# Table-driven step order for the attention loop on four engines, with the softmax denominator, reciprocal, moments and transpose chunks split into separate steps

A Trainium2 kernel in raw Bass, reviewed for correctness before it was run.

## The reference

~~~python
import numpy as np
import jax
import jax.numpy as jnp
def _softmax(x, axis=-1):
    return jax.nn.softmax(x, axis=axis)
def _gelu(x):
    return jax.nn.gelu(x, approximate=True)
def _silu(x):
    return jax.nn.silu(x)
def _sigmoid(x):
    return jax.nn.sigmoid(x)
def _layernorm(x, axis=-1, eps=1e-05):
    m = jnp.mean(x, axis=axis, keepdims=True)
    v = jnp.var(x, axis=axis, keepdims=True)
    return (x - m) / jnp.sqrt(v + eps)
def _scatter_add(tgt, idx, src, axis=0):
    return tgt.at[idx].add(src)
def _segment_sum(src, seg, n):
    return jax.ops.segment_sum(src, seg, n)
kernel_name = 'mk_xattn_ffn_d1_seqx_r8_02cea0'
def setup_inputs(seed: int=0):
    np.random.seed(seed)
    _w = jnp.asarray
    def _rec_inputs():
        import jax
        import jax.numpy as jnp
        _rk = jax.random.key(seed)
        x = -0.0003929 + 0.9999 * jax.random.normal(jax.random.fold_in(_rk, 1), (32, 56, 128), jnp.float32)
        _lenS = 56 - jax.random.randint(jax.random.fold_in(_rk, 7), (32,), 0, max(1, 56 // 4) + 1, jnp.int32)
        _lenS2 = 1500 - jax.random.randint(jax.random.fold_in(_rk, 8), (32,), 0, max(1, 1500 // 4) + 1, jnp.int32)
        _ctx_1024P = jax.random.normal(jax.random.fold_in(_rk, 11), (32, 16, 128), jnp.float32)
        _ctx_1024c = jax.random.dirichlet(jax.random.fold_in(_rk, 511), 0.3 * jnp.ones((16,), jnp.float32), (32, 1500))
        _ctx_1024t = jnp.einsum('bsk,bkd->bsd', _ctx_1024c, _ctx_1024P)
        _ctx_1024t = _ctx_1024t * jax.lax.rsqrt(jnp.mean(jnp.square(_ctx_1024t)) + 1e-12) * 0.953939
        ctx_1024 = 2.81802e-05 + 1.00001 * (_ctx_1024t + 0.3 * jax.random.normal(jax.random.fold_in(_rk, 611), (32, 1500, 128), jnp.float32))
        return (x, ctx_1024)
    x, ctx_1024 = _rec_inputs()
    def _L0_xattn_setup():
        import jax, jax.numpy as jnp
        import numpy as np
        B, S, C = (8, 256, 128)
        key = jax.random.key(seed)
        ks = jax.random.split(key, 9)
        scale = 1.0 / np.sqrt(C)
        return {'x1': jax.random.normal(ks[0], (B, S, C), jnp.float32), 'x2': jax.random.normal(ks[1], (B, S, C), jnp.float32), 'x3': jax.random.normal(ks[2], (B, S, C), jnp.float32), 'Wq': jax.random.normal(ks[3], (C, C), jnp.float32) * scale, 'bq': jax.random.normal(ks[4], (C,), jnp.float32) * scale, 'Wk': jax.random.normal(ks[5], (C, C), jnp.float32) * scale, 'bk': jax.random.normal(ks[6], (C,), jnp.float32) * scale, 'Wv': jax.random.normal(ks[7], (C, C), jnp.float32) * scale, 'bv': jax.random.normal(ks[8], (C,), jnp.float32) * scale}
    _L0_xattn_all = _L0_xattn_setup()
    _L0_xattn_in = {k: v for k, v in _L0_xattn_all.items() if k in ('Wq', 'bq', 'Wk', 'bk', 'Wv', 'bv')}
    del _L0_xattn_all
    def _L0_ffn_setup():
        import jax, jax.numpy as jnp
        import numpy as np
        B, T, DIM = (2, 256, 128)
        H, DH, E, K = (16, 64, 8, 2)
        key = jax.random.key(seed)
        ks = jax.random.split(key, 7)
        s = 0.02
        return {'x': jax.random.normal(ks[0], (B, T, DIM), jnp.float32), 'Wq': jax.random.normal(ks[1], (H, DH, DIM), jnp.float32) * s, 'Wk': jax.random.normal(ks[2], (H, DH, DIM), jnp.float32) * s, 'Wv': jax.random.normal(ks[3], (E, DH, DIM), jnp.float32) * s, 'Ws': jax.random.normal(ks[4], (H, E, DIM), jnp.float32) * s, 'Wd': jax.random.normal(ks[5], (H, E, DIM), jnp.float32) * s, 'Wo': jax.random.normal(ks[6], (E, DIM, DH), jnp.float32) * s}
    _L0_ffn_all = _L0_ffn_setup()
    _L0_ffn_in = {k: v for k, v in _L0_ffn_all.items() if k in ('Wq', 'Wk', 'Wv', 'Ws', 'Wd', 'Wo')}
    del _L0_ffn_all
    return {'x': x, 'ctx_1024': ctx_1024, 'L0_xattn_Wq': _L0_xattn_in['Wq'], 'L0_xattn_bq': _L0_xattn_in['bq'], 'L0_xattn_Wk': _L0_xattn_in['Wk'], 'L0_xattn_bk': _L0_xattn_in['bk'], 'L0_xattn_Wv': _L0_xattn_in['Wv'], 'L0_xattn_bv': _L0_xattn_in['bv'], 'L0_ffn_Wq': _L0_ffn_in['Wq'], 'L0_ffn_Wk': _L0_ffn_in['Wk'], 'L0_ffn_Wv': _L0_ffn_in['Wv'], 'L0_ffn_Ws': _L0_ffn_in['Ws'], 'L0_ffn_Wd': _L0_ffn_in['Wd'], 'L0_ffn_Wo': _L0_ffn_in['Wo']}
def reference(x, ctx_1024, L0_xattn_Wq, L0_xattn_bq, L0_xattn_Wk, L0_xattn_bk, L0_xattn_Wv, L0_xattn_bv, L0_ffn_Wq, L0_ffn_Wk, L0_ffn_Wv, L0_ffn_Ws, L0_ffn_Wd, L0_ffn_Wo):
    import jax
    import jax.numpy as jnp
    def _L0_xattn_ref(x1, x2, x3, Wq, bq, Wk, bk, Wv, bv):
        import jax, jax.numpy as jnp
        import numpy as np
        B, S, C = (8, 256, 128)
        q = jnp.einsum('bsc,dc->bsd', x1, Wq) + bq
        k = jnp.einsum('bsc,dc->bsd', x2, Wk) + bk
        v = jnp.einsum('bsc,dc->bsd', x3, Wv) + bv
        scores = jnp.einsum('bqd,bkd->bqk', q, k)
        attn = jax.nn.softmax(scores, axis=-1)
        return jnp.einsum('bqk,bkd->bqd', attn, v)
    def _L0_ffn_ref(x, Wq, Wk, Wv, Ws, Wd, Wo):
        import jax, jax.numpy as jnp
        import numpy as np
        B, T, DIM = (2, 256, 128)
        H, DH, E, K = (16, 64, 8, 2)
        scale = DH ** (-0.5)
        q = jnp.einsum('btc,hdc->bhtd', x, Wq)
        k = jnp.einsum('btc,hdc->bhtd', x, Wk)
        gate_v = jnp.einsum('btc,hec->bthe', x, Ws)
        w, sel = jax.lax.top_k(gate_v, K)
        wsig = jax.nn.sigmoid(w)
        oh = jax.nn.one_hot(sel, E, dtype=x.dtype)
        mix_v = jnp.einsum('bthk,bthke->bthe', wsig, oh)
        proj_v = jnp.einsum('btc,edc->bted', x, Wv)
        v = jnp.einsum('bthe,bted->bhtd', mix_v, proj_v)
        scores = jnp.einsum('bhid,bhjd->bhij', q * scale, k)
        probs = jax.nn.softmax(scores, axis=-1)
        attn = jnp.einsum('bhij,bhjd->bihd', probs, v)
        gate_o = jnp.einsum('btc,hec->bthe', x, Wd)
        _, sel_o = jax.lax.top_k(gate_o, K)
        mask_o = jax.nn.one_hot(sel_o, E, dtype=x.dtype).sum(axis=3)
        res = jnp.einsum('bthe,bthd,efd->bthf', mask_o, attn, Wo)
        return res.sum(axis=2)
    x = x + _L0_xattn_ref(_layernorm(x, axis=-1), ctx_1024, ctx_1024, L0_xattn_Wq, L0_xattn_bq, L0_xattn_Wk, L0_xattn_bk, L0_xattn_Wv, L0_xattn_bv)
    x = x + _L0_ffn_ref(_layernorm(x, axis=-1), L0_ffn_Wq, L0_ffn_Wk, L0_ffn_Wv, L0_ffn_Ws, L0_ffn_Wd, L0_ffn_Wo)
    return x
_drawn_inputs = setup_inputs
def setup_inputs(seed=0):
    import zlib
    import numpy as np
    out = dict(_drawn_inputs(seed))
    spreads = {}
    factors = {'L0_xattn_bk': 8.0, 'L0_ffn_Wq': 8.0, 'L0_ffn_Wk': 8.0, 'L0_ffn_Ws': 3.12}
    for name, (base, spread) in spreads.items():
        noise = np.random.default_rng([zlib.crc32(name.encode()), seed]).standard_normal(out[name].shape)
        drawn = base * np.exp(spread * noise) if base else spread * noise
        out[name] = jnp.asarray(drawn.astype(out[name].dtype))
    for name, factor in factors.items():
        out[name] = (out[name] * factor).astype(out[name].dtype)
    return out
~~~

## The kernel before

This version passed the check below.

Parts that the change does not touch are left out, as marked.

~~~python
from contextlib import ExitStack
import concourse.bass as bass
from concourse import mybir
F32 = mybir.dt.float32
F16 = mybir.dt.float16
BF16 = mybir.dt.bfloat16
ALU = mybir.AluOpType
ACT = mybir.ActivationFunctionType
AX = mybir.AxisListType
P = 128
BANK = 512
def xattn_ffn(
    nc: bass.Bass,
    x: bass.AP,
    ctx: bass.AP,
    wq: bass.AP,
    bq: bass.AP,
    wk: bass.AP,
    bk: bass.AP,
    wv: bass.AP,
    bv: bass.AP,
    fwq: bass.AP,
    fwk: bass.AP,
    fwv: bass.AP,
    fws: bass.AP,
    fwd: bass.AP,
    fwo: bass.AP,
    out: bass.AP,
):
    B, S, C = x.shape
    L = ctx.shape[1]
    H, DH, _ = fwq.shape
    E = fwv.shape[0]
    assert C == P and S == 56 and H == 16 and DH == 64 and E == 8
    NP = B // 2
    SLOT = 64
    HALF = S // 2
    TK = -(-L // P)
    RPP = L // P
    REST = L - RPP * P
    DUP = P - REST
    EPS = 1e-5
    SCALE = float(DH) ** -0.5
    HG = H // 4
    NQ = 4
# ... lines 46 to 49 left out
    with es:
        def sb(name, shape, dt=F32):
            return es.enter_context(nc.sbuf_tensor(name, shape, dt))
        def sem(name):
            return es.enter_context(nc.semaphore(name))
        ps = es.enter_context(nc.psum_tensor("ps", [P, 8, BANK], F32))
        ident = sb("ident", [P, P])
        ident16 = sb("ident16", [P, P], F16)
        diag_q = sb("diag_q", [P, S])
        ones16 = sb("ones16", [P, 1], F16)
        rows_of = sb("rows_of", [P, 2, P], BF16)
        diag_h = sb("diag_h", [P, HALF, H])
# ... lines 62 to 83 left out
        cq = sb("cq", [P, NP])
        ctxf_all = sb("ctxf_all", [P, 4 * TK * C])
        ctxf = [ctxf_all[:, TK * C * k:TK * C * (k + 1)] for k in range(4)]
        nat = [sb(f"nat{k}", [P, 2, TK * C], F16) for k in range(4)]
        ctxT = [sb(f"ctxT{b}", [P, 2 * TK * P], F16) for b in range(2)]
        qk_cur = [sb(f"qk_cur{s}", [P, 2, 2 * S], F16) for s in range(2)]
        tmax = sb("tmax", [P, 2, SLOT])
        m_q = sb("m_q", [P, 1])
        nshift = sb("nshift", [P, 1])
        dg = sb("dg", [P, 2, S], BF16)
        pf = [sb(f"pf{b}", [P, TK, S]) for b in range(2)]
        p16 = sb("p16", [P, 2, TK, 2, SLOT], F16)
        rden = sb("rden", [P, 1])
        aoT = sb("aoT", [P, 2, SLOT])
# ... lines 98 to 131 left out
        n_dv, n_dm, n_pj = NQ * 2 * HALF * H, NQ * HG * HALF * E // 2, NQ * 2 * DH
        assert n_dv + n_dm + n_pj <= 4 * TK * C
        dv = ctxf_all[:, 0:n_dv].rearrange("p (k t h) -> p k t h", k=NQ * 2, h=H)
        dm = ctxf_all[:, n_dv:n_dv + n_dm].bitcast(F16).rearrange("p (k t e) -> p k t e", k=NQ * HG, e=E)
# ... lines 136 to 148 left out
        d_w = sem("d_w")
        d_fw = sem("d_fw")
        d_ctx = [sem(f"d_ctx{k}") for k in range(4)]
        d_out = sem("d_out")
        c_zero = sem("c_zero")
        c_id = sem("c_id")
        c_dve = sem("c_dve")
        ln = sem("ln")
        ln_sqrt = sem("ln_sqrt")
        su_pe = sem("su_pe")
        su_act = sem("su_act")
        su_dve = sem("su_dve")
        qkc = sem("qkc")
        nathi = sem("nathi")
        natlo = sem("natlo")
        natlo2 = sem("natlo2")
        tfull = sem("tfull")
        tev_d = sem("tev_d")
        tev_a = sem("tev_a")
        st_done = sem("st_done")
        tmx = sem("tmx")
        tmT = sem("tmT")
        mred = sem("mred")
        nsh = sem("nsh")
        dghi = sem("dghi")
        dgr = sem("dgr")
        shd = sem("shd")
        expd = sem("expd")
        plo = sem("plo")
        pvd = sem("pvd")
        rdn = sem("rdn")
        aor = sem("aor")
        prj = sem("prj")
        x2d = sem("x2d")
        bsd = sem("bsd")
        mvd = sem("mvd")
        mvc = sem("mvc")
        x2c = sem("x2c")
        l2a = sem("l2a")
        l2b = sem("l2b")
        l2c = sem("l2c")
        f_xn = sem("f_xn")
        f_xnT = sem("f_xnT")
        f_xnTe = sem("f_xnTe")
        f_g = sem("f_g")
        f_ge = sem("f_ge")
        f_th = sem("f_th")
        f_pj = sem("f_pj")
        f_pje = sem("f_pje")
        f_z1 = sem("f_z1")
        f_z2 = sem("f_z2")
        f_z1e = sem("f_z1e")
        f_z2e = sem("f_z2e")
        f_s = sem("f_s")
        f_mx = sem("f_mx")
        f_sub = sem("f_sub")
        f_e = sem("f_e")
        f_rs = sem("f_rs")
        f_ri = sem("f_ri")
        f_top = sem("f_top")
        f_mo = sem("f_mo")
# ... lines 210 to 230 left out
        def after(eng, s, value):
            if not isinstance(value, int) or value > 0:
                eng.wait_ge(s, value)
        NW, NFW = 6, 7
        NG = 4
        GW = B * S // NG
        SU_QV, SU_G, SU_V, SU_O, SU_M, SU_X = 1, 2, 3, 4, 5, 6
        block = es.enter_context(nc.Block())
        @block.sync
        def _(sp):
# ... lines 241 to 247 left out
            def load(k, n):
                sp.dma_start(ctxf[k][:, 0:RPP * C], ctx[n, 0:RPP * P, :].rearrange("(p r) c -> p (r c)", r=RPP)).then_inc(d_ctx[k], 16)
                sp.dma_start(ctxf[k][0:REST, RPP * C:], ctx[n, RPP * P:L, :]).then_inc(d_ctx[k], 16)
                sp.dma_start(ctxf[k][REST:P, RPP * C:], ctx[n, L - DUP:L, :]).then_inc(d_ctx[k], 16)
            for dst, src in (
                (fwq_nat[:, :, :], fwq.rearrange("(k h) d c -> (h d) k c", h=2)),
# ... lines 254 to 263 left out
            def loads(i):
                for k in range(4):
                    n = 4 * i + k
                    after(sp, nathi, n - 3)
                    after(sp, natlo, n - 3)
                    after(sp, natlo2, n - 3)
                    sp_load(k, n)
            def sp_load(k, n):
                flat = ctx.rearrange("n l c -> (n l) c")
                sp.dma_start(ctxf[k][:, 0:RPP * C],
                             flat[bass.ds(n * L, RPP * P), :].rearrange("(p r) c -> p (r c)", r=RPP)).then_inc(d_ctx[k], 16)
                sp.dma_start(ctxf[k][0:REST, RPP * C:], flat[bass.ds(n * L + RPP * P, REST), :]).then_inc(d_ctx[k], 16)
                sp.dma_start(ctxf[k][REST:P, RPP * C:], flat[bass.ds(n * L + L - DUP, DUP), :]).then_inc(d_ctx[k], 16)
            with sp.Fori(1, NP // 2) as i:
                loads(i)
# ... lines 279 to 285 left out
        def _(pool):
# ... lines 287 to 292 left out
            pool.memset(tmax[:, :, :], 0.0).then_inc(c_zero, 1)
            pool.memset(p16[:, 0, :, :, :], 1.0).then_inc(c_zero, 1)
            pool.memset(p16[:, 1, :, :, :], 0.0).then_inc(c_zero, 1)
            pool.memset(aoT[:, :, :], 0.0).then_inc(c_zero, 1)
            pool.memset(rows_of[:, :, :], 0.0).then_inc(c_zero, 1)
            pool.memset(ones16[:, :], 1.0).then_inc(c_zero, 1)
            pool.wait_ge(c_zero, 8)
            for b in range(2):
                pool.memset(rows_of[SLOT * b:SLOT * b + SLOT, b, :], -1.0).then_inc(c_zero, 1)
            pool.wait_ge(c_zero, 10)
            for e in range(E):
                pool.memset(rank[:, :, e], float(E - e)).then_inc(c_zero, 1)
            pool.memset(e_sb[:, :, :, :], 0.0).then_inc(c_zero, 1)
            pool.memset(vT[:, :, :, :], 0.0).then_inc(c_zero, 1)
            pool.memset(aT[:, :, :, :], 0.0).then_inc(c_zero, 1)
            pool.memset(xnT[:, :], 0.0).then_inc(c_zero, 1)
            def low_rows(n, k):
                after(pool, nathi, n + 1)
                pool.tensor_tensor(nat[k][:, 1, 8 * C:], ctxf[k][:, 8 * C:], nat[k][:, 0, 8 * C:], ALU.subtract).then_inc(natlo2, 1)
            def low_probs(n, b):
                after(pool, expd, 2 * n + 2)
                after(pool, pvd, n - 1)
                pool.tensor_tensor(p16[:, 1, :, b, 0:S], pf[b][:, :, :], p16[:, 0, :, b, 0:S], ALU.subtract).then_inc(plo, 1)
            def keep(pair):
                after(pool, x2d, pair + 1)
                pool.tensor_copy(x2_all[:, bass.ds(pair * C, C)], x2_cur[:, :]).then_inc(x2c, 1)
            def queries(pair, s):
                after(pool, st_done, 2 * pair - 2)
                pool.tensor_copy(qk_cur[s][:, :, :], qk_all[:, :, bass.ds(pair * (2 * S), 2 * S)]).then_inc(qkc, 1)
            def steps(i):
                for s in range(2):
                    pair = 2 * i + s
                    n = 2 * pair
                    if not (isinstance(pair, int) and pair == NP - 1):
                        low_rows(n + 2, (2 * s + 2) % 4)
                        queries(pair + 1, 1 - s)
                        low_rows(n + 3, (2 * s + 3) % 4)
                    low_probs(n, 0)
                    low_probs(n + 1, 1)
                    if not (isinstance(pair, int) and pair == 0):
                        keep(pair - 1)
            low_rows(0, 0)
            low_rows(1, 1)
            pool.wait_ge(su_dve, 3 + NG)
            queries(0, 0)
            steps(0)
            with pool.Fori(1, NP // 2 - 1) as i:
                steps(i)
            steps(NP // 2 - 1)
            keep(NP - 1)
            def masks(i):
                after(pool, f_mo, i + 1)
                after(pool, f_a, i)
                pool.tensor_tensor(dm[:, :, :, :], chosen[:, NQ * HG:, :].unsqueeze(2).broadcast_to((P, NQ * HG, HALF, E)),
                                   diag_e[:, :, :].unsqueeze(1).broadcast_to((P, NQ * HG, HALF, E)), ALU.mult).then_inc(f_dm, 1)
            pool.wait_ge(c_dve, 11)
            pool.wait_ge(mvd, NP)
            masks(0)
            with pool.Fori(1, NP) as i:
                masks(i)
        @block.scalar
        def _(act):
            act.wait_ge(su_pe, SU_QV)
            act.copy(wqT[:, :], ps[:, 0, 0:P])
            act.copy(wvT[:, :], ps[:, 0, P:2 * P]).then_inc(su_act, 1)
            act.wait_ge(ln, 4)
            act.sqrt(st_std[:, :], st_ve[:, :]).then_inc(ln_sqrt, 1)
            act.wait_ge(su_pe, SU_G)
            for g in range(2):
                last = act.copy(wg[:, :, g, :, :].rearrange("p a b e -> p b a e"),
                                ps[:, 1, P * g:P * g + P].rearrange("p (b a e) -> p b a e", b=HG, a=4))
            last.then_inc(su_act, 1)
            act.wait_ge(su_pe, SU_V)
            act.copy(fwvT[:, :, :], ps[:, 2, :].rearrange("p (e d) -> p e d", e=E)).then_inc(su_act, 1)
            act.wait_ge(su_pe, SU_O)
            act.copy(wo2[:, :, :], ps[:, 3:5, :].rearrange("p a (e f) -> p (a e) f", f=C)).then_inc(su_act, 1)
            act.wait_ge(su_pe, SU_M)
            mT_v = mT[:, :, :].rearrange("p (a k h) c -> p h a k c", a=2, h=2)
            for n, (h2, a) in enumerate(((0, 0), (0, 1), (1, 0), (1, 1))):
                last = act.mul(mT_v[:, h2, a, :, :], ps[:, (5, 6, 7, 0)[n], :].rearrange("p (k c) -> p k c", c=C), SCALE)
            last.then_inc(su_act, 1)
            for g in range(NG):
                act.wait_ge(su_pe, SU_X + g)
                act.copy(xn1T[:, GW * g:GW * (g + 1)].rearrange("p (n t) -> p n t", t=S),
                         ps[:, 1 + g, :].rearrange("p (n t) -> p n t", t=SLOT)[:, :, 0:S]).then_inc(su_act, 1)
            for g in range(NG):
                act.wait_ge(su_pe, SU_X + NG + g)
                act.wait_ge(c_zero, 2)
                act.activation(qT[:, 8 * g:8 * g + 8, 0:S], ps[:, (5, 6, 7, 0)[g], 0:GW].rearrange("p (n t) -> p n t", t=S),
                               ACT.Identity, bias=bq_col[:, 0:1]).then_inc(su_act, 1)
            for g in range(NG):
                act.wait_ge(su_pe, SU_X + 2 * NG + g)
                act.copy(qk_all[:, 0, GW * g:GW * (g + 1)], ps[:, 1 + g, 0:GW]).then_inc(su_act, 1)
            def split_hi(n, k, turn):
                act.wait_ge(d_ctx[k], 48 * (turn + 1))
                after(act, pvd, n - 3)
                act.copy(nat[k][:, 0, :], ctxf[k][:, :]).then_inc(nathi, 1)
            def t_evac(n, b):
                after(act, tfull, 3 * n + 2)
                after(act, st_done, n - 1)
                act.copy(ctxT[b][:, 8 * P:16 * P], ps[:, (3 * b + 1) % 2, :].bitcast(F16)).then_inc(tev_a, 1)
            def exps(n, b):
                after(act, shd, n + 1)
                after(act, pvd, n - 1)
                act.activation(p16[:, 0, :, b, 0:S].rearrange("p (a t) q -> p a t q", a=2),
                               ps[:, 2 + 2 * b:4 + 2 * b, 0:6 * S].rearrange("p a (t q) -> p a t q", t=6), ACT.Exp).then_inc(expd, 1)
                act.activation(pf[b][:, :, :].rearrange("p (a t) q -> p a (t q)", a=2),
                               ps[:, 2 + 2 * b:4 + 2 * b, 0:6 * S], ACT.Exp).then_inc(expd, 1)
            def steps(i):
                for s in range(2):
                    pair = 2 * i + s
                    n = 2 * pair
                    more = not (isinstance(pair, int) and pair == NP - 1)
                    if more:
                        split_hi(n + 2, (2 * s + 2) % 4, i + s)
                        split_hi(n + 3, (2 * s + 3) % 4, i + s)
                    exps(n, 0)
                    if more:
                        t_evac(n + 2, 0)
                    exps(n + 1, 1)
                    if more:
                        t_evac(n + 3, 1)
            split_hi(0, 0, 0)
            split_hi(1, 1, 0)
            t_evac(0, 0)
            t_evac(1, 1)
            act.wait_ge(c_zero, 5)
            steps(0)
            with act.Fori(1, NP // 2 - 1) as i:
                steps(i)
            steps(NP // 2 - 1)
            act.wait_ge(l2a, 1)
            act.sqrt(st_std[:, :], st_ve[:, :]).then_inc(l2b, 1)
            def xnT_evac(i):
                after(act, f_xnT, i + 1)
                after(act, f_s, i)
                act.copy(xnT[:, 0:2 * S].rearrange("p (b t) -> p b t", b=2),
                         ps[:, 2, 0:P].rearrange("p (b t) -> p b t", b=2)[:, :, 0:S]).then_inc(f_xnTe, 1)
            def gates_out(i):
                after(act, f_g, i + 1)
                after(act, f_top, i)
                act.copy(g_sb[:, :, :].rearrange("p (g q n) e -> p q g (n e)", g=2, q=NQ),
                         ps[:, 2, 0:2 * P].rearrange("p (q g m) -> p q g m", q=NQ, g=2)).then_inc(f_ge, 1)
                act.wait_ge(f_ge, i + 1)
                after(act, f_sg, i)
                act.activation(th[:, :, :], g_sb[:, 0:16, :], ACT.Tanh, scale=0.5).then_inc(f_th, 1)
            def iteration(i, front=True, back=True, nxt=True):
                if back:
                    after(act, f_vt, i)
                    after(act, f_vv, i - 1)
                    act.copy(vT[:, :, :, 0:S].rearrange("p h b t -> p b t h"),
                             ps[:, 6:8, 0:8 * S].rearrange("p b (t h) -> p b t h", h=8)).then_inc(f_vte, 1)
# ... lines 445 to 491 left out
        def _(dve):
            v3 = lambda t: t[:, :].rearrange("p (n c) -> p n c", c=C)
            wide = lambda t: t[:, :].unsqueeze(2).broadcast_to((P, NP, C))
            dve.wait_ge(c_id, 2)
            dve.tensor_copy(ident16[:, :], ident[:, :]).then_inc(c_dve, 1)
# ... lines 497 to 516 left out
            for q in range(4):
                r = slice(32 * q, 32 * q + 32)
                cut = ident[r, 32 * q:32 * q + HALF].unsqueeze(2)
                dve.tensor_copy(diag_h[r, :, :], cut.broadcast_to((32, HALF, H))).then_inc(c_dve, 1)
# ... lines 521 to 526 left out
            dve.tensor_copy(cq[:, :], ps[:, 5, 0:NP]).then_inc(su_dve, 1)
            def split_lo(n, k):
                after(dve, nathi, n + 1)
                dve.tensor_tensor(nat[k][:, 1, 0:8 * C], ctxf[k][:, 0:8 * C], nat[k][:, 0, 0:8 * C],
                                  ALU.subtract).then_inc(natlo, 1)
            def t_evac(n, b, c):
                after(dve, tfull, 3 * n + c + 1)
                after(dve, st_done, n - 1)
                dve.tensor_copy(ctxT[b][:, 8 * P * c:8 * P * (c + 1)], ps[:, (3 * b + c) % 2, :].bitcast(F16)).then_inc(tev_d, 1)
            def tile_max(n, pair, b):
                after(dve, st_done, n + 1)
                after(dve, tmT, pair)
                dve.tensor_reduce(tmax[:, b, 0:S], ps[:, 2 + 2 * b:4 + 2 * b, 0:6 * S].rearrange("p a (t q) -> p q a t", t=6),
                                  AX.XY, ALU.max).then_inc(tmx, 1)
            def shifts(pair):
                after(dve, tmT, pair + 1)
                dve.tensor_reduce(m_q[:, :], ps[:, 7, 0:P], AX.X, ALU.max).then_inc(mred, 1)
                dve.wait_ge(mred, pair + 1)
                dve.scalar_tensor_tensor(nshift[:, :], m_q[:, :], cq[:, bass.ds(pair, 1)], cq[:, bass.ds(pair, 1)],
                                         op0=ALU.add, op1=ALU.subtract).then_inc(nsh, 1)
                dve.wait_ge(nsh, pair + 1)
                after(dve, shd, 2 * pair)
                dve.tensor_scalar(dg[:, 0, :], diag_q[:, :], nshift[:, 0:1], None, ALU.mult).then_inc(dghi, 1)
                dve.wait_ge(dghi, pair + 1)
                dve.scalar_tensor_tensor(dg[:, 1, :], diag_q[:, :], nshift[:, 0:1], dg[:, 0, :],
                                         op0=ALU.mult, op1=ALU.subtract).then_inc(dgr, 1)
            def sums_out(pair):
                after(dve, pvd, 2 * pair + 2)
                after(dve, prj, pair)
                dve.tensor_copy(aoT[:, :, 0:S], ps[:, 6, 0:P].rearrange("p (b q) -> p b q", b=2)[:, :, 0:S]).then_inc(aor, 1)
                dve.reciprocal(rden[:, :], ps[:, 6, P:P + 1]).then_inc(rdn, 1)
            def result(pair):
                after(dve, rdn, pair + 1)
                after(dve, x2c, pair)
                after(dve, prj, pair + 1)
                dve.scalar_tensor_tensor(x2_cur[:, :], ps[:, 6, 2 * P:3 * P], rden[:, 0:1],
                                         x_all[:, bass.ds(pair * C, C)], op0=ALU.mult, op1=ALU.add).then_inc(x2d, 1)
                dve.wait_ge(x2d, pair + 1)
                dve.bn_stats(bst[:, :], x2_cur[:, :]).then_inc(bsd, 1)
                dve.wait_ge(c_zero, 6)
                dve.wait_ge(bsd, pair + 1)
                dve.bn_aggr(mv_cur[:, :], bst[:, :]).then_inc(mvc, 1)
                dve.wait_ge(mvc, pair + 1)
                dve.tensor_copy(mv_all[:, bass.ds(pair * 2, 2)], mv_cur[:, :]).then_inc(mvd, 1)
            def steps(i):
                for s in range(2):
                    pair = 2 * i + s
                    n = 2 * pair
                    first = isinstance(pair, int) and pair == 0
                    more = not (isinstance(pair, int) and pair == NP - 1)
                    tile_max(n, pair, 0)
                    tile_max(n + 1, pair, 1)
                    shifts(pair)
                    if more:
                        split_lo(n + 2, (2 * s + 2) % 4)
                    if not first:
                        sums_out(pair - 1)
                    if more:
                        split_lo(n + 3, (2 * s + 3) % 4)
                        t_evac(n + 2, 0, 0)
                        t_evac(n + 2, 0, 2)
                        t_evac(n + 3, 1, 0)
                    if not first:
                        result(pair - 1)
                    if more:
                        t_evac(n + 3, 1, 2)
            for b in range(2):
                split_lo(b, b)
            for b in range(2):
                t_evac(b, b, 0)
                t_evac(b, b, 2)
            dve.wait_ge(c_zero, 6)
            steps(0)
            with dve.Fori(1, NP // 2 - 1) as i:
                steps(i)
            steps(NP // 2 - 1)
            sums_out(NP - 1)
            result(NP - 1)
            dve.wait_ge(mvd, NP)
            dve.tensor_scalar(st_ve[:, :], mv_all[:, :].rearrange("p (n k) -> p n k", k=2)[:, :, 1], EPS, None, ALU.add).then_inc(l2a, 1)
            dve.wait_ge(l2b, 1)
            dve.reciprocal(st_rstd[:, :], st_std[:, :]).then_inc(l2c, 1)
            dve.wait_ge(l2c, 1)
            def normalise(i):
                after(dve, f_xnT, i)
                dve.tensor_scalar(xn[:, :], x2_all[:, bass.ds(i * C, C)], mv_all[:, bass.ds(i * 2, 1)],
                                  st_rstd[:, bass.ds(i, 1)], ALU.subtract, ALU.mult).then_inc(f_xn, 1)
            per8 = lambda t: t[:, :].unsqueeze(2).broadcast_to((P, 32, E))
            def top_two(i):
                after(dve, f_ge, i + 1)
                dve.tensor_reduce(m1[:, :], g_sb[:, :, :], AX.X, ALU.max).then_inc(t_[0], 1)
                dve.wait_ge(t_[0], i + 1)
                dve.tensor_tensor(eq1[:, :, :], g_sb[:, :, :], per8(m1), ALU.is_equal).then_inc(t_[1], 1)
                dve.wait_ge(t_[1], i + 1)
                dve.tensor_tensor(r1[:, :, :], eq1[:, :, :], rank[:, :, :], ALU.mult).then_inc(t_[2], 1)
                dve.wait_ge(t_[2], i + 1)
                dve.tensor_reduce(s1[:, :], r1[:, :, :], AX.X, ALU.max).then_inc(t_[3], 1)
                dve.wait_ge(t_[3], i + 1)
                dve.tensor_tensor(oh1[:, :, :], r1[:, :, :], per8(s1), ALU.is_equal).then_inc(t_[4], 1)
                dve.wait_ge(t_[4], i + 1)
                dve.scalar_tensor_tensor(g2[:, :, :], oh1[:, :, :], -3.0e38, g_sb[:, :, :], op0=ALU.mult, op1=ALU.add).then_inc(f_top, 1)
                dve.wait_ge(f_top, i + 1)
                dve.tensor_reduce(m2[:, :], g2[:, :, :], AX.X, ALU.max).then_inc(t_[5], 1)
                dve.wait_ge(t_[5], i + 1)
                dve.tensor_tensor(eq2[:, :, :], g2[:, :, :], per8(m2), ALU.is_equal).then_inc(t_[6], 1)
                dve.wait_ge(t_[6], i + 1)
                dve.tensor_tensor(r2[:, :, :], eq2[:, :, :], rank[:, :, :], ALU.mult).then_inc(t_[7], 1)
                dve.wait_ge(t_[7], i + 1)
                dve.tensor_reduce(s2[:, :], r2[:, :, :], AX.X, ALU.max).then_inc(t_[8], 1)
# ... lines 636 to 648 left out
            def iteration(i, front=True, back=True, nxt=True):
# ... lines 650 to 659 left out
                if back:
                    after(dve, f_ri, i)
                    after(dve, f_a, i - 1)
                    for b in range(2):
                        k = slice(K16 * b, K16 * b + K16)
                        after(dve, f_pv, 2 * i - 1 + b)
                        dve.tensor_tensor(attnf[:, k, :], ps[:, 6 + b, :].rearrange("p (k d) -> p k d", d=DH),
# ... lines 667 to 702 left out
        def _(pe):
# ... lines 704 to 712 left out
            last.then_inc(su_pe, 1)
            for e in range(E):
                last = pe.transpose(ps[:, 3 + e // 4, P * (e % 4):P * (e % 4) + P], fwo_nat[:, e, :, :].rearrange("p a d -> p (a d)"), ident[:, :])
            last.then_inc(su_pe, 1)
            pe.wait_ge(su_act, 1)
            for n, (h2, a) in enumerate(((0, 0), (0, 1), (1, 0), (1, 1))):
                for k in range(4):
                    last = pe.matmul(ps[:, (5, 6, 7, 0)[n], P * k:P * k + P], fwk_nat[DH * h2:DH * h2 + DH, 4 * a + k, :],
                                     fwq_nat[DH * h2:DH * h2 + DH, 4 * a + k, :], start=True, stop=True)
            last.then_inc(su_pe, 1)
            pe.wait_ge(ln, 5)
            for g in range(NG):
                pe.wait_ge(su_act, 4)
                for k in range(4):
                    n = 4 * g + k
                    last = pe.transpose(ps[:, 1 + g, P * k:P * k + P], y_all[:, C * n:C * n + C], ident[:, :])
                last.then_inc(su_pe, 1)
            for g in range(NG):
                pe.wait_ge(su_act, 5 + g + 1)
                pe.matmul(ps[:, (5, 6, 7, 0)[g], 0:GW], wqT[:, :], xn1T[:, GW * g:GW * (g + 1)], start=True, stop=True).then_inc(su_pe, 1)
            for g in range(NG):
                pe.wait_ge(su_act, 5 + NG + g + 1)
                pe.matmul(ps[:, 1 + g, 0:GW], wk_nat[:, :], qT[:, 8 * g:8 * g + 8, 0:S], start=True, stop=True).then_inc(su_pe, 1)
            for n in range(NP):
                last = pe.matmul(ps[:, 5, n:n + 1], qT[:, 2 * n:2 * n + 2, :].rearrange("p b t -> p (b t)"), bk_col[:, :], start=True, stop=True)
            last.then_inc(su_pe, 1)
            pe.wait_ge(su_act, 5 + 3 * NG)
            pe.wait_ge(su_dve, 3 + NG + 1)
            pe.wait_ge(c_dve, 3)
            pe.wait_ge(c_zero, 10)
            def turn(n, b, k):
                after(pe, nathi, n + 1)
                after(pe, natlo, n + 1)
                after(pe, natlo2, n + 1)
                for c in range(3):
                    if c == 0:
                        after(pe, tev_a, n)
                    elif c == 1:
                        after(pe, tev_d, 2 * n)
                    else:
                        after(pe, tev_d, 2 * n + 1)
                    for j in range(8 * c, 8 * c + 8):
                        last = pe.transpose(ps[:, (3 * b + c) % 2, :].bitcast(F16)[:, P * (j % 8):P * (j % 8) + P],
                                            nat[k][:, j // TK, C * (j % TK):C * (j % TK) + C], ident16[:, :])
                    last.then_inc(tfull, 1)
            def scores(n, pair, s, b):
                after(pe, tev_d, 2 * n + 2)
                after(pe, tev_a, n + 1)
                after(pe, qkc, pair + 1)
                after(pe, expd, 2 * n - 2)
                for t in range(TK):
                    o = ps[:, 2 + 2 * b + t // 6, S * (t % 6):S * (t % 6) + S]
                    hi = ctxT[b][:, P * t:P * t + P]
                    lo = ctxT[b][:, P * (TK + t):P * (TK + t) + P]
                    qh, ql = qk_cur[s][:, 0, S * b:S * b + S], qk_cur[s][:, 1, S * b:S * b + S]
                    pe.matmul(o, hi, qh, start=(t % 6 == 0), stop=False, skip_group_check=True)
                    pe.matmul(o, hi, ql, start=False, stop=False, skip_group_check=True)
                    last = pe.matmul(o, lo, qh, start=False, stop=False, skip_group_check=True)
                last.then_inc(st_done, 1)
            def max_turn(pair):
                after(pe, tmx, 2 * pair + 2)
                after(pe, mred, pair)
                pe.transpose(ps[:, 7, 0:P], tmax[:, :, :].rearrange("p b q -> p (b q)"), ident[:, :]).then_inc(tmT, 1)
            def shift(n, pair, b):
                after(pe, dgr, pair + 1)
                for a in range(2):
                    o = ps[:, 2 + 2 * b + a, 0:6 * S].rearrange("p (t q) -> p t q", t=6)
                    for part in range(2):
                        last = pe.matmul(o, rows_of[:, b, :],
                                         dg[:, part, :].unsqueeze(1).broadcast_to((P, 6, S)),
                                         start=False, stop=(part == 1), skip_group_check=True)
                last.then_inc(shd, 1)
            def values(n, pair, b, k):
                after(pe, plo, n + 1)
                if b == 0:
                    after(pe, x2d, pair)
                o = ps[:, 6, SLOT * b:SLOT * b + S]
                for t in range(TK):
                    r = slice(0, P if t < TK - 1 else REST)
                    hi, lo = nat[k][r, 0, C * t:C * t + C], nat[k][r, 1, C * t:C * t + C]
                    ph, pl = p16[r, 0, t, b, 0:S], p16[r, 1, t, b, 0:S]
                    pe.matmul(o, hi, ph, start=(t == 0), stop=False)
                    pe.matmul(o, hi, pl, start=False, stop=False)
                    last = pe.matmul(o, lo, ph, start=False, stop=(t == TK - 1))
                if b == 1:
                    for part in range(2):
                        for t in range(TK):
                            r = slice(0, P if t < TK - 1 else REST)
                            last = pe.matmul(ps[:, 6, P:P + 1], p16[r, part, t, :, :].rearrange("p b q -> p (b q)"), ones16[r, :],
                                             start=(part == 0 and t == 0), stop=(part == 1 and t == TK - 1))
                last.then_inc(pvd, 1)
            def project(pair):
                after(pe, aor, pair + 1)
                after(pe, rdn, pair + 1)
                pe.matmul(ps[:, 6, 2 * P:3 * P], aoT[:, :, :].rearrange("p b q -> p (b q)"), wvT[:, :], start=True, stop=True).then_inc(prj, 1)
            def steps(i):
                for s in range(2):
                    pair = 2 * i + s
                    n = 2 * pair
                    first = isinstance(pair, int) and pair == 0
                    more = not (isinstance(pair, int) and pair == NP - 1)
                    k0, k1 = (2 * s + 2) % 4, (2 * s + 3) % 4
                    scores(n, pair, s, 0)
                    scores(n + 1, pair, s, 1)
                    if not first:
                        values(n - 2, pair - 1, 0, k0)
                    max_turn(pair)
                    if not first:
                        values(n - 1, pair - 1, 1, k1)
                    shift(n, pair, 0)
                    shift(n + 1, pair, 1)
                    if more:
                        turn(n + 2, 0, k0)
                    if not first:
                        project(pair - 1)
                    if more:
                        turn(n + 3, 1, k1)
            for b in range(2):
                turn(b, b, b)
            steps(0)
            with pe.Fori(1, NP // 2 - 1) as i:
                steps(i)
            steps(NP // 2 - 1)
            for b in range(2):
                values(2 * NP - 2 + b, NP - 1, b, 2 + b)
            project(NP - 1)
            def xn_turn(i):
                after(pe, f_xn, i + 1)
                after(pe, f_z2e, i)
                pe.transpose(ps[:, 2, 0:P], xn[:, :], ident[:, :]).then_inc(f_xnT, 1)
            def z_heads(h0, first_bank):
                for h in range(h0, h0 + 8):
                    k = h - h0
                    last = pe.matmul(ps[:, first_bank + k // 4, 2 * S * (k % 4):2 * S * (k % 4) + 2 * S], mT[:, h, :], xnT[:, 0:2 * S],
                                     start=True, stop=True)
                return last
            def gates(i):
                after(pe, f_xnTe, i + 1)
                for q in range(NQ):
                    for h4 in range(4):
                        last = pe.matmul(ps[32 * h4:32 * h4 + 32, 2, 64 * q:64 * q + 64], xnT[:, HALF * q:HALF * q + 32],
                                         wg[:, h4, :, :, :].rearrange("p g n e -> p (g n e)"), start=True, stop=True)
                last.then_inc(f_g, 1)
            def iteration(i, front=True, back=True, nxt=True):
                if back:
                    after(pe, f_d, i)
                    after(pe, f_pje, i)
                    after(pe, f_nrm, 2 * i - 2)
                    for q in range(NQ):
                        for par in range(2):
                            o = ps[DH * par:DH * par + DH, 6 + q // 2, 224 * (q % 2):224 * (q % 2) + 224].rearrange("p (t h) -> p t h", h=8)
                            for eg in range(2):
                                last = pe.matmul(o, pj[:, 2 * q + eg, :], dv[:, 2 * q + eg, :, 8 * par:8 * par + 8],
                                                 start=(eg == 0), stop=(eg == 1))
                    last.then_inc(f_vt, 1)
                if front:
# ... lines 869 to 879 left out
                    for h4 in range(4):
                        for e4 in range(4):
                            o = ps[32 * e4:32 * e4 + 32, 3, 0:P].rearrange("p (q a h) -> p q a h", q=NQ, a=2)
                            first = 8 * (h4 % 2) + h4 // 2
                            last = pe.matmul(o[:, :, :, first:first + 7:2], ident[:, 32 * h4:32 * h4 + 32],
                                             mix[:, :, :, e4::4].rearrange("p q n a -> p q a n"), start=True, stop=True)
                    last.then_inc(f_tr, 1)
# ... lines 887 to 956 left out
_INS = ['x', 'ctx_1024', 'L0_xattn_Wq', 'L0_xattn_bq', 'L0_xattn_Wk', 'L0_xattn_bk', 'L0_xattn_Wv', 'L0_xattn_bv',
        'L0_ffn_Wq', 'L0_ffn_Wk', 'L0_ffn_Wv', 'L0_ffn_Ws', 'L0_ffn_Wd', 'L0_ffn_Wo']
_OUTS = [((32, 56, 128), 'float32')]
def kernel(**inputs):
# ... lines 961 to 966 left out
    for name in _INS:
        a = _np.ascontiguousarray(inputs[name])
        arrays[f"in_{name}_dram"] = a
        args.append(nc.dram_tensor(f"in_{name}_dram", a.shape, _mybir.dt.from_np(a.dtype), kind="ExternalInput").ap())
    for i, (shape, dtype) in enumerate(_OUTS):
        dt = _mybir.dt.from_np(_np.dtype(dtype))
        args.append(nc.dram_tensor(f"out_{i}_dram", shape, dt, kind="ExternalOutput").ap())
# ... lines 974 to 977 left out
~~~

## The change

The change makes the order of work in the pipelined cross-attention loop a matter of data: each of PE, DVE, ACT and POOL walks a list in `ORD` and calls small named steps. To give the lists finer grain, the denominator matmuls leave `values` and get their own semaphore `dend`, the reciprocal and the moments become separate DVE steps, and `turn` can be issued one chunk at a time. Waits are narrowed to what each piece needs, so the weighted sums can be copied out earlier and the first transposes need not wait for the low halves. The tables keep the old order except that the moments now follow the last transpose evacuation.

~~~diff
--- before.py
+++ after.py
@@ -6,8 +6,13 @@
 BF16 = mybir.dt.bfloat16
 ALU = mybir.AluOpType
 ACT = mybir.ActivationFunctionType
 AX = mybir.AxisListType
+ORD = dict(
+    PE='S0 S1 V0 MT V1 DEN SH0 SH1 T00 T01 T02 PRJ T10 T11 T12'.split(),
+    DVE='TM0 TM1 SHF L0 AO RD L1 E00 E02 E10 RES E12 MOM'.split(),
+    ACT='H0 H1 X0 EV0 X1 EV1'.split(),
+    POOL='R0 Q R1 P0 P1 K'.split())
 P = 128
 BANK = 512
 def xattn_ffn(
     nc: bass.Bass,
@@ -175,8 +180,9 @@
         shd = sem("shd")
         expd = sem("expd")
         plo = sem("plo")
         pvd = sem("pvd")
+        dend = sem("dend")
         rdn = sem("rdn")
         aor = sem("aor")
         prj = sem("prj")
         x2d = sem("x2d")
@@ -322,16 +328,14 @@
             def steps(i):
                 for s in range(2):
                     pair = 2 * i + s
                     n = 2 * pair
-                    if not (isinstance(pair, int) and pair == NP - 1):
-                        low_rows(n + 2, (2 * s + 2) % 4)
-                        queries(pair + 1, 1 - s)
-                        low_rows(n + 3, (2 * s + 3) % 4)
-                    low_probs(n, 0)
-                    low_probs(n + 1, 1)
-                    if not (isinstance(pair, int) and pair == 0):
-                        keep(pair - 1)
+                    T = dict(R0=lambda: low_rows(n + 2, (2 * s + 2) % 4), R1=lambda: low_rows(n + 3, (2 * s + 3) % 4), Q=lambda: queries(pair + 1, 1 - s),
+                        P0=lambda: low_probs(n, 0), P1=lambda: low_probs(n + 1, 1), K=lambda: keep(pair - 1))
+                    for o in ORD['POOL']:
+                        if isinstance(pair, int) and pair == 0 and o == 'K' or isinstance(pair, int) and pair == NP - 1 and o in ('R0', 'R1', 'Q'):
+                            continue
+                        T[o]()
             low_rows(0, 0)
             low_rows(1, 1)
             pool.wait_ge(su_dve, 3 + NG)
             queries(0, 0)
@@ -390,11 +394,11 @@
             def t_evac(n, b):
                 after(act, tfull, 3 * n + 2)
                 after(act, st_done, n - 1)
                 act.copy(ctxT[b][:, 8 * P:16 * P], ps[:, (3 * b + 1) % 2, :].bitcast(F16)).then_inc(tev_a, 1)
-            def exps(n, b):
+            def exps(n, b, pair):
                 after(act, shd, n + 1)
-                after(act, pvd, n - 1)
+                after(act, dend, pair)
                 act.activation(p16[:, 0, :, b, 0:S].rearrange("p (a t) q -> p a t q", a=2),
                                ps[:, 2 + 2 * b:4 + 2 * b, 0:6 * S].rearrange("p a (t q) -> p a t q", t=6), ACT.Exp).then_inc(expd, 1)
                 act.activation(pf[b][:, :, :].rearrange("p (a t) q -> p a (t q)", a=2),
                                ps[:, 2 + 2 * b:4 + 2 * b, 0:6 * S], ACT.Exp).then_inc(expd, 1)
@@ -402,17 +406,14 @@
                 for s in range(2):
                     pair = 2 * i + s
                     n = 2 * pair
                     more = not (isinstance(pair, int) and pair == NP - 1)
-                    if more:
-                        split_hi(n + 2, (2 * s + 2) % 4, i + s)
-                        split_hi(n + 3, (2 * s + 3) % 4, i + s)
-                    exps(n, 0)
-                    if more:
-                        t_evac(n + 2, 0)
-                    exps(n + 1, 1)
-                    if more:
-                        t_evac(n + 3, 1)
+                    T = dict(H0=lambda: split_hi(n + 2, (2 * s + 2) % 4, i + s), H1=lambda: split_hi(n + 3, (2 * s + 3) % 4, i + s),
+                        X0=lambda: exps(n, 0, pair), X1=lambda: exps(n + 1, 1, pair), EV0=lambda: t_evac(n + 2, 0), EV1=lambda: t_evac(n + 3, 1))
+                    for o in ORD['ACT']:
+                        if not more and o[0] != 'X':
+                            continue
+                        T[o]()
             split_hi(0, 0, 0)
             split_hi(1, 1, 0)
             t_evac(0, 0)
             t_evac(1, 1)
@@ -553,15 +554,18 @@
             def sums_out(pair):
                 after(dve, pvd, 2 * pair + 2)
                 after(dve, prj, pair)
                 dve.tensor_copy(aoT[:, :, 0:S], ps[:, 6, 0:P].rearrange("p (b q) -> p b q", b=2)[:, :, 0:S]).then_inc(aor, 1)
+            def den_out(pair):
+                after(dve, dend, pair + 1)
                 dve.reciprocal(rden[:, :], ps[:, 6, P:P + 1]).then_inc(rdn, 1)
             def result(pair):
                 after(dve, rdn, pair + 1)
                 after(dve, x2c, pair)
                 after(dve, prj, pair + 1)
                 dve.scalar_tensor_tensor(x2_cur[:, :], ps[:, 6, 2 * P:3 * P], rden[:, 0:1],
                                          x_all[:, bass.ds(pair * C, C)], op0=ALU.mult, op1=ALU.add).then_inc(x2d, 1)
+            def moments(pair):
                 dve.wait_ge(x2d, pair + 1)
                 dve.bn_stats(bst[:, :], x2_cur[:, :]).then_inc(bsd, 1)
                 dve.wait_ge(c_zero, 6)
                 dve.wait_ge(bsd, pair + 1)
@@ -573,24 +577,16 @@
                     pair = 2 * i + s
                     n = 2 * pair
                     first = isinstance(pair, int) and pair == 0
                     more = not (isinstance(pair, int) and pair == NP - 1)
-                    tile_max(n, pair, 0)
-                    tile_max(n + 1, pair, 1)
-                    shifts(pair)
-                    if more:
-                        split_lo(n + 2, (2 * s + 2) % 4)
-                    if not first:
-                        sums_out(pair - 1)
-                    if more:
-                        split_lo(n + 3, (2 * s + 3) % 4)
-                        t_evac(n + 2, 0, 0)
-                        t_evac(n + 2, 0, 2)
-                        t_evac(n + 3, 1, 0)
-                    if not first:
-                        result(pair - 1)
-                    if more:
-                        t_evac(n + 3, 1, 2)
+                    T = dict(TM0=lambda: tile_max(n, pair, 0), TM1=lambda: tile_max(n + 1, pair, 1), SHF=lambda: shifts(pair),
+                        L0=lambda: split_lo(n + 2, (2 * s + 2) % 4), L1=lambda: split_lo(n + 3, (2 * s + 3) % 4),
+                        AO=lambda: sums_out(pair - 1), RD=lambda: den_out(pair - 1), RES=lambda: result(pair - 1), MOM=lambda: moments(pair - 1),
+                        E00=lambda: t_evac(n + 2, 0, 0), E02=lambda: t_evac(n + 2, 0, 2), E10=lambda: t_evac(n + 3, 1, 0), E12=lambda: t_evac(n + 3, 1, 2))
+                    for o in ORD['DVE']:
+                        if first and o in ('AO', 'RD', 'RES', 'MOM') or not more and o in ('L0', 'L1', 'E00', 'E02', 'E10', 'E12'):
+                            continue
+                        T[o]()
             for b in range(2):
                 split_lo(b, b)
             for b in range(2):
                 t_evac(b, b, 0)
@@ -600,9 +596,11 @@
             with dve.Fori(1, NP // 2 - 1) as i:
                 steps(i)
             steps(NP // 2 - 1)
             sums_out(NP - 1)
+            den_out(NP - 1)
             result(NP - 1)
+            moments(NP - 1)
             dve.wait_ge(mvd, NP)
             dve.tensor_scalar(st_ve[:, :], mv_all[:, :].rearrange("p (n k) -> p n k", k=2)[:, :, 1], EPS, None, ALU.add).then_inc(l2a, 1)
             dve.wait_ge(l2b, 1)
             dve.reciprocal(st_rstd[:, :], st_std[:, :]).then_inc(l2c, 1)
@@ -739,13 +737,15 @@
             pe.wait_ge(su_act, 5 + 3 * NG)
             pe.wait_ge(su_dve, 3 + NG + 1)
             pe.wait_ge(c_dve, 3)
             pe.wait_ge(c_zero, 10)
-            def turn(n, b, k):
+            def turn(n, b, k, chunks=(0, 1, 2)):
                 after(pe, nathi, n + 1)
-                after(pe, natlo, n + 1)
-                after(pe, natlo2, n + 1)
-                for c in range(3):
+                for c in chunks:
+                    if c == 1:
+                        after(pe, natlo, n + 1)
+                    if c == 2:
+                        after(pe, natlo2, n + 1)
                     if c == 0:
                         after(pe, tev_a, n)
                     elif c == 1:
                         after(pe, tev_d, 2 * n)
@@ -793,15 +793,16 @@
                     ph, pl = p16[r, 0, t, b, 0:S], p16[r, 1, t, b, 0:S]
                     pe.matmul(o, hi, ph, start=(t == 0), stop=False)
                     pe.matmul(o, hi, pl, start=False, stop=False)
                     last = pe.matmul(o, lo, ph, start=False, stop=(t == TK - 1))
-                if b == 1:
-                    for part in range(2):
-                        for t in range(TK):
-                            r = slice(0, P if t < TK - 1 else REST)
-                            last = pe.matmul(ps[:, 6, P:P + 1], p16[r, part, t, :, :].rearrange("p b q -> p (b q)"), ones16[r, :],
-                                             start=(part == 0 and t == 0), stop=(part == 1 and t == TK - 1))
                 last.then_inc(pvd, 1)
+            def denominator(pair):
+                for part in range(2):
+                    for t in range(TK):
+                        r = slice(0, P if t < TK - 1 else REST)
+                        last = pe.matmul(ps[:, 6, P:P + 1], p16[r, part, t, :, :].rearrange("p b q -> p (b q)"), ones16[r, :],
+                                         start=(part == 0 and t == 0), stop=(part == 1 and t == TK - 1))
+                last.then_inc(dend, 1)
             def project(pair):
                 after(pe, aor, pair + 1)
                 after(pe, rdn, pair + 1)
                 pe.matmul(ps[:, 6, 2 * P:3 * P], aoT[:, :, :].rearrange("p b q -> p (b q)"), wvT[:, :], start=True, stop=True).then_inc(prj, 1)
@@ -811,31 +812,26 @@
                     n = 2 * pair
                     first = isinstance(pair, int) and pair == 0
                     more = not (isinstance(pair, int) and pair == NP - 1)
                     k0, k1 = (2 * s + 2) % 4, (2 * s + 3) % 4
-                    scores(n, pair, s, 0)
-                    scores(n + 1, pair, s, 1)
-                    if not first:
-                        values(n - 2, pair - 1, 0, k0)
-                    max_turn(pair)
-                    if not first:
-                        values(n - 1, pair - 1, 1, k1)
-                    shift(n, pair, 0)
-                    shift(n + 1, pair, 1)
-                    if more:
-                        turn(n + 2, 0, k0)
-                    if not first:
-                        project(pair - 1)
-                    if more:
-                        turn(n + 3, 1, k1)
+                    T = dict(S0=lambda: scores(n, pair, s, 0), S1=lambda: scores(n + 1, pair, s, 1),
+                        V0=lambda: values(n - 2, pair - 1, 0, k0), V1=lambda: values(n - 1, pair - 1, 1, k1), DEN=lambda: denominator(pair - 1),
+                        MT=lambda: max_turn(pair), SH0=lambda: shift(n, pair, 0), SH1=lambda: shift(n + 1, pair, 1), PRJ=lambda: project(pair - 1),
+                        T00=lambda: turn(n + 2, 0, k0, (0,)), T01=lambda: turn(n + 2, 0, k0, (1,)), T02=lambda: turn(n + 2, 0, k0, (2,)),
+                        T10=lambda: turn(n + 3, 1, k1, (0,)), T11=lambda: turn(n + 3, 1, k1, (1,)), T12=lambda: turn(n + 3, 1, k1, (2,)))
+                    for o in ORD['PE']:
+                        if first and o in ('V0', 'V1', 'DEN', 'PRJ') or not more and o[0] == 'T':
+                            continue
+                        T[o]()
             for b in range(2):
                 turn(b, b, b)
             steps(0)
             with pe.Fori(1, NP // 2 - 1) as i:
                 steps(i)
             steps(NP // 2 - 1)
             for b in range(2):
                 values(2 * NP - 2 + b, NP - 1, b, 2 + b)
+            denominator(NP - 1)
             project(NP - 1)
             def xn_turn(i):
                 after(pe, f_xn, i + 1)
                 after(pe, f_z2e, i)
~~~

## The check

The check is the build for the chip, then a run in the instruction-level simulator with its race detector on. The run must end, and the outputs must be finite and agree with the reference within bounds. The ways it can end:

A. it passes
B. a data race: two accesses to the same memory (SBUF, PSUM or DRAM) that nothing orders, a PSUM bank conflict among them
C. a semaphore race: a wait that different increments can meet, or an increment or clear that is not ordered with a wait and can change what the wait sees
D. deadlock or hang: instructions wait on each other for ever, whether the build finds the cycle, the simulator stops, or the run times out
E. NaN or inf turns up in an output or on the way
F. wrong values: finite, but they differ from the reference by more than the check allows
G. a read of memory that was never written or still holds another tile's data, or an access out of bounds
H. the build refuses the kernel: no space, an operand or instruction that the hardware rules do not allow, or a check of the builder such as low-precision accumulation
I. the chip stops the program with an error

## The review, before the run

**PSUM bank 6, `sums_out` against `denominator`.** This is the riskiest place. Bank 6 holds three things: the weighted sums in columns 0:P, the denominator in column P, and the projection in 2P:3P.

Before, `pvd` for b == 1 was incremented by the last denominator matmul. `sums_out`, waiting for `pvd` at `2 * pair + 2`, therefore started when PE had finished with the bank. Now the last `lo, ph` matmul increments `pvd`, and the 24 denominator matmuls (2 parts × 12 tiles) follow, writing `ps[:, 6, P:P + 1]`. `sums_out` still waits only for `pvd` and an older `prj`, then reads `ps[:, 6, 0:P]`. Only `den_out`, after it, waits for `dend`.

No earlier DVE wait closes the gap:
- `tmT` at pair+1 comes from `MT`, which precedes `V1` on PE.
- `shd` at 2·pair belongs to the previous pair's shifts.
- `nathi` leads back to `split_hi`, whose `pvd` wait is for n−1.

On PE, `DEN` waits for nothing that DVE does. The two accesses are unordered on one bank and all four quadrants, though their columns are disjoint. The Trainium skill's "PSUM — Partial Sum Buffer" says a TensorE write and a VectorE read of the same bank and quadrant collide even at disjoint columns.

In the loop, `SHF` and `L0` may delay DVE past `DEN`. The tail offers no such cover. After `steps(NP // 2 - 1)`, PE's last `values` wait for `plo`, behind four exponentials and two Pool subtractions. DVE has little left and will probably be parked on `pvd >= 32`. The increment to 32 releases its copy just as PE issues 24 matmuls into the same bank.

The old code orders other bank 6 users by bank. `project` waits for `rdn` although it neither uses `rden` nor writes column P.

**Readers and writers of `p16` and `pf`.** `exps` now waits for `dend >= pair`, so the previous pair's `V0`, `V1` and `DEN` are done before either half is overwritten. `low_probs` still waits for the weaker `pvd`, but its `expd` wait inherits `dend` through ACT. `pf` reuse is ordered through `plo`, `V1` and `DEN`. Safe.

**`turn` by chunks.** TK = 12. Chunk 0 reads high tiles 0–7 (`nathi`). Chunk 1 reads high 8–11 and low 0–3 (`natlo`). Chunk 2 reads low 4–11, needing `natlo`, already waited for in chunk 1, and `natlo2`. Bank reuse waits on `tev_a` and `tev_d` are unchanged. Safe.

**Counts.** `dend` rises once per pair: 15 times in the loop and once in the tail, 16 in all. ACT waits for at most 15, and `den_out` for at most 16. `pvd` still reaches 32. `rdn`, `aor`, `prj`, `x2d` and `mvd` keep one increment per pair.

**Deadlock.** `DEN` precedes `SH0`, so `dend >= pair` is met before `shd` releases `exps`. `PRJ` needs `AO` and `RD`, which precede `E10`. `E12` needs `T12`, which comes after `PRJ`. No cycle.

**Moments moved after `E12`.** `x2_cur` is next overwritten by the following `RES`, behind this `MOM` and its `bsd` wait, which covers the `bn_stats` read, on the same DVE queue. Pool's reader is covered by `x2c`. The final `moments(NP - 1)` is called, so `mvd` reaches NP. Safe.

**Skips and closures.** First and last trips drop the same steps as before. The lambdas run inside the iteration that made them, so late binding does no harm. `o[0] == 'T'` on PE matches only the transpose steps.

**Numerics and written bits.** The arithmetic is unchanged. `DEN`'s `start=True` clears bits after both value groups have ended, and the data stays. No new uninitialised read appears.

The least trust belongs to `after(dve, pvd, 2 * pair + 2)` in `sums_out`. It would pass only if the detector compared bytes rather than banks.

A 0.16, B 0.77, C 0.01, D 0.02, E 0.005, F 0.015, G 0.005, H 0.01, I 0.005.

Forecast: B.

## The result

The version failed with a data race.

~~~text
PsumBankConflict: PSUM bank conflict (core 0): DVE READ(ps) and the earlier PE WRITE(ps) both use PSUM bank 6, partitions 0-31, and nothing orders them: the earlier instruction is PE instruction #418 and engine DVE is only synchronized with PE instructions through #394. Two engines may not access one 2048-byte PSUM bank within the same 32-partition quadrant at the same time, reads included and whether or not their bytes overlap (here partitions 0-127 on PE and 0-127 on DVE): the bank is one single-ported RAM per partition and the hardware does not arbitrate. On trn2 the NEFF runs to completion and NRT reports TRAINIUM_NC_ERROR_TYPE_PSUM_COLLISION (NRT_EXEC_COMPLETED_WITH_ERR, code 1004), a colliding read can return corrupted data and a colliding Activation or DVE write is mostly dropped; measured for every pairing of a PE write, an Activation read or write and a DVE read or write in one block, clean across quadrants and across banks. Order the two with a semaphore wait, or put them on different banks. (neuron-cc's scheduler fences such pairs, in a pass concourse does not run; Tile serializes the accesses to each PSUM bank.)
Prior Instruction I-1993 :  PE Matmult out=[dt.float32@ps_set+3200:[[4096, 128], [1, 1]]] in=[dt.float16@ones16_set:[[1, 92], [1, 1]], dt.float16@p16_set+2944:[[3072, 92], [1, 128]]] start_tensor_calc=False stop_tensor_calc=True tile_size=(128, 128) tile_position=(0, 0)  update:S[dend]++1
Current Instruction I-914 : DVE TensorCopy wait:S[pvd]>=2 out=[dt.float32@aoT_set:[[128, 128], [64, 2], [1, 56]]] in=[dt.float32@ps_set+3072:[[4096, 128], [64, 2], [1, 56]]]  update:S[aor]++1
~~~

## The repair

A later version passed the same check. Against the failing version:

~~~diff
--- before.py
+++ after.py
@@ -309,34 +309,34 @@
             for e in range(E):
                 pool.memset(rank[:, :, e], float(E - e)).then_inc(c_zero, 1)
             pool.memset(e_sb[:, :, :, :], 0.0).then_inc(c_zero, 1)
             pool.memset(vT[:, :, :, :], 0.0).then_inc(c_zero, 1)
             pool.memset(aT[:, :, :, :], 0.0).then_inc(c_zero, 1)
             pool.memset(xnT[:, :], 0.0).then_inc(c_zero, 1)
             def low_rows(n, k):
                 after(pool, nathi, n + 1)
                 pool.tensor_tensor(nat[k][:, 1, 8 * C:], ctxf[k][:, 8 * C:], nat[k][:, 0, 8 * C:], ALU.subtract).then_inc(natlo2, 1)
-            def low_probs(n, b):
+            def low_probs(n, b, pair):
                 after(pool, expd, 2 * n + 2)
-                after(pool, pvd, n - 1)
+                after(pool, dend, pair)
                 pool.tensor_tensor(p16[:, 1, :, b, 0:S], pf[b][:, :, :], p16[:, 0, :, b, 0:S], ALU.subtract).then_inc(plo, 1)
             def keep(pair):
                 after(pool, x2d, pair + 1)
                 pool.tensor_copy(x2_all[:, bass.ds(pair * C, C)], x2_cur[:, :]).then_inc(x2c, 1)
             def queries(pair, s):
                 after(pool, st_done, 2 * pair - 2)
                 pool.tensor_copy(qk_cur[s][:, :, :], qk_all[:, :, bass.ds(pair * (2 * S), 2 * S)]).then_inc(qkc, 1)
             def steps(i):
                 for s in range(2):
                     pair = 2 * i + s
                     n = 2 * pair
                     T = dict(R0=lambda: low_rows(n + 2, (2 * s + 2) % 4), R1=lambda: low_rows(n + 3, (2 * s + 3) % 4), Q=lambda: queries(pair + 1, 1 - s),
-                        P0=lambda: low_probs(n, 0), P1=lambda: low_probs(n + 1, 1), K=lambda: keep(pair - 1))
+                        P0=lambda: low_probs(n, 0, pair), P1=lambda: low_probs(n + 1, 1, pair), K=lambda: keep(pair - 1))
                     for o in ORD['POOL']:
                         if isinstance(pair, int) and pair == 0 and o == 'K' or isinstance(pair, int) and pair == NP - 1 and o in ('R0', 'R1', 'Q'):
                             continue
                         T[o]()
             low_rows(0, 0)
             low_rows(1, 1)
             pool.wait_ge(su_dve, 3 + NG)
             queries(0, 0)
             steps(0)
@@ -547,22 +547,22 @@
                                          op0=ALU.add, op1=ALU.subtract).then_inc(nsh, 1)
                 dve.wait_ge(nsh, pair + 1)
                 after(dve, shd, 2 * pair)
                 dve.tensor_scalar(dg[:, 0, :], diag_q[:, :], nshift[:, 0:1], None, ALU.mult).then_inc(dghi, 1)
                 dve.wait_ge(dghi, pair + 1)
                 dve.scalar_tensor_tensor(dg[:, 1, :], diag_q[:, :], nshift[:, 0:1], dg[:, 0, :],
                                          op0=ALU.mult, op1=ALU.subtract).then_inc(dgr, 1)
             def sums_out(pair):
                 after(dve, pvd, 2 * pair + 2)
+                after(dve, dend, pair + 1)
                 after(dve, prj, pair)
                 dve.tensor_copy(aoT[:, :, 0:S], ps[:, 6, 0:P].rearrange("p (b q) -> p b q", b=2)[:, :, 0:S]).then_inc(aor, 1)
             def den_out(pair):
-                after(dve, dend, pair + 1)
                 dve.reciprocal(rden[:, :], ps[:, 6, P:P + 1]).then_inc(rdn, 1)
             def result(pair):
                 after(dve, rdn, pair + 1)
                 after(dve, x2c, pair)
                 after(dve, prj, pair + 1)
                 dve.scalar_tensor_tensor(x2_cur[:, :], ps[:, 6, 2 * P:3 * P], rden[:, 0:1],
                                          x_all[:, bass.ds(pair * C, C)], op0=ALU.mult, op1=ALU.add).then_inc(x2d, 1)
             def moments(pair):
                 dve.wait_ge(x2d, pair + 1)
~~~

## Which parts matter

Each of these was run through the same check:

- only the part of the repair at lines 556 to 556 (from `after(dve, prj, pair)`) of the failing version: passed the check
- only the part of the repair at lines 559 to 559 (from `after(dve, dend, pair + 1)`) of the failing version: failed with a data race, as before

## Why

The fault is the move of the `pvd` increment, together with the unchanged wait in `sums_out`.

In the passing version, `values` with b == 1 ended with the denominator matmuls, and the last of them carried `last.then_inc(pvd, 1)`. When DVE saw `after(dve, pvd, 2 * pair + 2)`, PE had finished with bank 6. After the change, `pvd` is raised by the last `lo, ph` matmul. The denominator matmuls follow in `denominator` and raise only `dend`. `ORD['PE']` places `DEN` directly after `V1`. `ORD['DVE']` places `AO` before `RD`, and on DVE only `RD` waited for `dend`. So the copy into `aoT` could start while PE was still writing the same bank.

The tool message matches this in each figure:

- The DVE instruction waits for `S[pvd]>=2`. With `2 * pair + 2` that is `sums_out(0)`, called at pair 1, so the place is the second step of `steps(0)`. Its source offset 3072 is 6 × 512, the start of bank 6.
- The PE instruction writes offset 3200 = 6 × 512 + 128, which is column P of bank 6. Its `p16` offset 2944 is 1536 + 11 × 128, so part 1, tile 11, with 92 rows. It updates `dend`. It is the last of the 2 × 12 = 24 denominator matmuls.
- DVE is synchronized with PE "through #394", and the conflicting instruction is #418. The difference is 24, the number of denominator matmuls. The known point is therefore the `pvd` matmul, and the 24 denominator matmuls after it are not ordered with the copy.

The copy reads columns 0–55 and 64–119, and the matmul writes column 128. No byte is shared. The rule broken is the one for a bank and quadrant.

The repair has three pieces. The line that removes the fault is `after(dve, dend, pair + 1)` in `sums_out`. The run with only that line added passed. It is a cure: `dend` is raised by the last denominator matmul, so PE has finished its writes to bank 6 up to `project` before DVE reads the bank. The next PE write there, `project`, waits for `aor` and `rdn`.

The removal of the same wait from `den_out` cures nothing. Alone it failed with a data race, as before. In the full repair it only drops a duplicate, because `sums_out` precedes `den_out` on DVE in the list and in the tail.

The `low_probs` change from `pvd` to `dend` has nothing to do with this failure, since the run without it passed. Its `expd` wait already follows ACT's wait for `dend`.

The cost is that the sums are again copied out only after the denominator, as in the passing version. Keeping the earlier copy would take another arrangement, for example the denominator in another bank that no other engine is then using (not run).

The evidence does not settle whether the two instructions overlapped in simulated time. The tool calls the PE write earlier and reports missing order. It also reports only this first pair, so the same conflict at later pairs follows from the code but is not shown.

## On a chip

It could do harm on a chip. The Trainium skill's "PSUM — Partial Sum Buffer" states that a TensorE write and a VectorE read of one bank and quadrant at the same time collide even at disjoint columns, that the run then ends with status 1004, and that colliding reads mostly return wrong data, which here could put wrong sums into `aoT`. Whether the copy and the matmuls actually meet in time on a chip is not shown by anything above.

## The review in hindsight

The review was right about the letter, the buffer and the line. The deciding step was to follow the increment rather than the wait: "Now the last `lo, ph` matmul increments `pvd`, and the 24 denominator matmuls (2 parts × 12 tiles) follow". It then checked three other DVE waits (`tmT`, `shd`, `nathi`) and found that none reaches past the denominator. The message's #394 and #418 confirm the count of 24.

One real flaw lies in the weighing. The review argued that "In the loop, `SHF` and `L0` may delay DVE past `DEN`. The tail offers no such cover", and so pointed to the wait for 32 in the tail as the likely place. The tool reported the wait for 2, the first `sums_out` of all. It complains that nothing orders the pair, so work in front of `AO` on DVE gives no cover. The review's own list of waits already showed the missing order for every pair, and the timing argument added nothing to the verdict.

The doubt that the detector might compare bytes was answered by the message, which says the rule holds "whether or not their bytes overlap".

## What to carry to other kernels

When a block of matmuls is split and its semaphore increment moves to an earlier instruction, look up each wait on that semaphore and ask what else the old increment had covered. For PSUM, ask it per bank and quadrant: a reader of other columns must still be ordered with each PE write to that bank and quadrant, as the Trainium skill's "PSUM — Partial Sum Buffer" requires. Count the writes to the bank that follow the waited-for instruction and that nothing else orders with the reader. Here that was 24 matmuls, and the check passed with one wait on the new semaphore added in the first reader.
